# A change to a kernel

A Trainium2 kernel in raw Bass. Each change is traced through the code before it is run; then its result is given, and at the end why.

## The inputs

The reference program's inputs, by name, type and shape:

~~~text
L0_attn_x: float32 [16, 512, 128]
L0_attn_Wq: float32 [128, 128]
L0_attn_Wk: float32 [128, 128]
L0_attn_Wv: float32 [128, 128]
L0_attn_Wo: float32 [128, 128]
L0_attn_W_down_kv: float32 [128, 32]
L0_attn_W_up_k: float32 [32, 128]
L0_attn_W_up_v: float32 [32, 128]
L0_ffn_wq: float32 [128, 128]
L0_ffn_wk: float32 [128, 128]
L0_ffn_wv: float32 [128, 128]
L0_ffn_wo: float32 [128, 128]
L0_ffn_w_router: float32 [128, 8]
L0_ffn_wg: float32 [8, 128, 384]
L0_ffn_wu: float32 [8, 128, 384]
L0_ffn_wd: float32 [8, 384, 128]
L0_ffn_g1: float32 [128]
L0_ffn_g2: float32 [128]
~~~

## The kernel

This version passes the check below. Parts that the changes do not touch are left out, as marked.

~~~python
from contextlib import ExitStack
import numpy as np
import concourse.bass as bass
from concourse import mybir
F32 = mybir.dt.float32
BF16 = mybir.dt.bfloat16
I32 = mybir.dt.int32
ALU = mybir.AluOpType
ACT = mybir.ActivationFunctionType
AX = mybir.AxisListType
P = 128
BATCH, SEQ, D = 16, 512, 128
HEADS, HD = 16, 8
QT = SEQ // P
LATENT = 32
# ... lines 16 to 18 left out
CLAMP = 10000.0
SCALE = float(1.0 / (np.sqrt(np.float32(D)) + 1e-8))
LN_EPS, RMS_EPS = 1e-5, 1e-6
NEG = -3.0e38
DECAYED, CAUSAL = 1, 2
# ... lines 24 to 31 left out
Q_UP, K_DOWN, Q_DOWN, K_UP = range(4)
# ... lines 33 to 42 left out
def wait_apart(eng, passed, sem, value):
    wait(eng, sem, value)
    if not isinstance(value, int):
        eng.sem_inc(passed, 1)
def finishing(b, g, par, ka, kp):
    if g < 2:
        return (b - 1, g + 2, 1 - par, kp) if kp else None
    return (b, g - 2, par, ka) if ka else None
def flushed(b, g, par, ka, kp):
    if g < 3:
        return (b - 1, g + 1, 1 - par, kp) if kp else None
    return (b, 0, par, ka) if ka else None
def scored(b, g, par, ka, kp):
    if g == 0:
        return (b - 1, GROUPS - 1, 1 - par, kp) if kp else None
    return (b, g - 1, par, ka) if ka else None
def attention_program(nc, t, decayed, sems, bounded=None):
    batches = decayed + BATCH
    again = "" if decayed else "_again"
    def tensors_before(p, kind):
        return 4 * p if kind == DECAYED else 4 * decayed + 2 * (p - decayed)
    def max_loads(b, g, kind):
        s, n = GROUPS * b + g, GROUPS * decayed
# ... lines 66 to 68 left out
    def prep_chain(p, kind):
        return PREP_CHAIN[DECAYED] * (p if kind == DECAYED else decayed) + \
            (0 if kind == DECAYED else PREP_CHAIN[CAUSAL] * (p - decayed))
    def run_stream(eng, body):
        body(-1, 1, None, None, DECAYED if decayed else CAUSAL)
        for kind, first in ((DECAYED, 0), (CAUSAL, decayed)):
            if kind == DECAYED and not decayed:
# ... lines 76 to 89 left out
    with ctx:
# ... lines 91 to 108 left out
        ident = sb("ident", [P, P])
# ... lines 110 to 113 left out
        x_in = sb("x_in", [P, QT, D])
        xn = sb("xn", [P, QT, D])
        xr = sb("xr", [P, QT, D])
        x_t = sb("x_t", [P, SEQ])
        y = sb("y", [P, QT, D])
# ... lines 119 to 138 left out
        wq = {DECAYED: sb("wq_a", [P, D]), CAUSAL: sb("wq_f", [P, D])}
        wk = {DECAYED: sb("wk_a", [P, D]), CAUSAL: sb("wk_f", [P, D])}
        wv = {DECAYED: sb("wv_a", [P, D]), CAUSAL: sb("wv_f", [P, D])}
        wo = {DECAYED: sb("wo_a", [P, D]), CAUSAL: sb("wo_f", [P, D])}
# ... lines 143 to 145 left out
        squares = sb("squares", [P, 2])
# ... lines 147 to 151 left out
        bank = pb("bank", [P, SEQ])
        bank_bf = bank[:, :].bitcast(BF16)
        sp_passed, dve_passed, pool_passed = sem("sp_passed"), sem("dve_passed"), sem("pool_passed")
        consts_loaded = sem("consts_loaded")
        wkv_loaded = sem("wkv_loaded")
        dve_setup = sem("dve_setup")
        pool_setup = sem("pool_setup")
        fold_made = sem("fold_made")
        fold_taken = sem("fold_taken")
# ... lines 161 to 167 left out
        xn_ready = sem("xn_ready")
        xr_ready = sem("xr_ready")
# ... lines 170 to 174 left out
        v_made, v_taken = sem("v_made"), sem("v_taken")
# ... lines 176 to 186 left out
        max_rows_loaded = sem("max_rows_loaded")
        b_scored, b_exped, b_masked = sem("b_scored"), sem("b_exped"), sem("b_masked")
        pv_done, pv_taken = sem("pv_done"), sem("pv_taken")
        ot_made, ot_taken = sem("ot_made"), sem("ot_taken")
        inverse_ready = sem("inverse_ready")
        oo_made, oo_taken = sem("oo_made"), sem("oo_taken")
        y_made, y_taken = sem("y_made"), sem("y_taken")
        y_bn_done = sem("y_bn_done")
        y_moments_ready = sem("y_moments_ready")
        y_chain = sem("y_chain")
        y_normed = sem("y_normed")
        residual_loaded = sem("residual_loaded")
        y_ready = sem("y_ready")
        y_stored = sem("y_stored")
        block = ctx.enter_context(nc.Block())
        CONSTS = [(ident, t["ident"]), (g1, t["g1"].rearrange("(d a) -> d a", a=1)),
                  (wq[DECAYED], t["Wq"]), (wo[DECAYED], t["Wo"]),
                  (wq[CAUSAL], t["wq"]), (wk[CAUSAL], t["wk"]), (wv[CAUSAL], t["wv"]),
                  (wo[CAUSAL], t["wo"]), (grow, t["grow" if decayed else "cosines"]),
                  (shrink, t["shrink" if decayed else "sines"]),
                  (decay, t["decay"]), (causal, t["causal"])]
        wk_in, wv_in = xr[:, 0, :], xr[:, 1, :]
        up_k, up_v = xr[0:LATENT, 2, :], xr[0:LATENT, 3, :]
        down = y[:, 0, 0:LATENT]
        wkv, wkv_t = y[:, 1, :], y[:, 2, :]
# ... lines 212 to 218 stand in the diff
                sp.dma_start(dst[:, :], src).then_inc(consts_loaded, 16)
            wait_apart(sp, sp_passed, pool_setup, 2)
            wait_apart(sp, sp_passed, dve_setup, 2)
            for keys in (stacked(0, K_DOWN), stacked(1, K_DOWN), stacked(0, K_UP)):
                sp.dma_start(keys[MAX_ROW:MAX_ROW + 3, :, :],
                             ones3[:, :].unsqueeze(1).to_broadcast([3, HEADS, SEQ])).then_inc(ones_loaded, 16)
            wait_apart(sp, sp_passed, ones_loaded, 48)
            def load_max_rows(grp):
                b, g, par, kind = grp
                s = GROUPS * b + g
                wait_apart(sp, sp_passed, maxt_taken, s + 1)
                h = HEADS_PER_GROUP * g
                for q in (Q_UP, Q_DOWN)[:1 if kind == CAUSAL else 2]:
                    for i in range(3):
                        sp.dma_start(stacked(par, q)[MAX_ROW + i:MAX_ROW + i + 1, h:h + HEADS_PER_GROUP, :],
                                     max_t[HEADS_PER_GROUP * i:HEADS_PER_GROUP * (i + 1), :])\
                          .then_inc(max_rows_loaded, 16)
            def store_parts(p, kind, par, i):
                wait_apart(sp, sp_passed, part2_ready, tensors_before(p, kind) + i + 1)
                k = STACKS[kind][i]
                dst = t["scratch"][par, k].rearrange("h d n s -> (h d) n s")
                for first, end, part in Q_RUNS if k in (Q_UP, Q_DOWN) else K_RUNS:
                    n = end - first
                    src = parts[:, i, 0:n, :] if k in (Q_UP, Q_DOWN) else \
                        parts[:, i, part:part + 1, :].to_broadcast([P, n, SEQ])
                    sp.dma_start(dst[:, first:end, :], src).then_inc(parts_stored, 16)
            def load_stack(par, k, h0, h1, signal):
                src = t["scratch"][par, k, h0:h1].rearrange("h d n s -> (d n) h s")
                sp.dma_start(stacked(par, k)[0:TERM_ROWS, h0:h1, :], src).then_inc(signal, 16)
# ... lines 248 to 260 left out
            def body(b, par, ka, kp, kn):
                p, q = b + 1, b - 1
                if kn:
                    wait_apart(sp, sp_passed, xn_ready, p)
                    wait_apart(sp, sp_passed, y_ready, b - 1)
                    if kn == CAUSAL and decayed:
                        wait_apart(sp, sp_passed, y_stored, 16 * (p - decayed + 1))
                    src = t["x"][p] if kn == DECAYED else t["x1"][p - decayed]
                    sp.dma_start(x_in[:, :, :], src.rearrange("(t p) d -> p t d", p=P)).then_inc(x_loaded, 16)
                if kn == CAUSAL and ka == DECAYED:
                    wait_apart(sp, sp_passed, k_taken, decayed)
                    sp.dma_start(grow[:, :], t["cosines"]).then_inc(rope_loaded, 16)
                    sp.dma_start(shrink[:, :], t["sines"]).then_inc(rope_loaded, 16)
                if kp:
                    load_max_rows(scored(b, 0, par, ka, kp))
                if ka == DECAYED:
                    load_far(b, 1, par)
                if kn == CAUSAL:
                    wait_apart(sp, sp_passed, xn_ready, p + 1)
                    sp.dma_start(t["ln_x1"][p - decayed].rearrange("(t p) d -> p t d", p=P), xn[:, :, :])\
                      .then_inc(ln_stored, 16)
                if ka:
                    load_max_rows(scored(b, 1, par, ka, kp))
                if ka == DECAYED:
                    load_far(b, 2, par)
                if kp:
# ... lines 287 to 289 left out
                    if kp == CAUSAL:
                        wait_apart(sp, sp_passed, ln_stored, 16 * (q - decayed + 1))
                    src = t["x"][q] if kp == DECAYED else t["ln_x1"][q - decayed]
                    sp.dma_start(residual[:, :, :], src.rearrange("(t p) d -> p t d", p=P))\
                      .then_inc(residual_loaded, 16)
                if kn:
                    for i in range(len(STACKS[kn])):
                        store_parts(p, kn, 1 - par, i)
                if ka:
                    load_max_rows(scored(b, 2, par, ka, kp))
                if ka == DECAYED:
                    load_far(b, 3, par)
                if kn:
                    load_near(p, kn, 1 - par)
                if ka:
                    load_max_rows(scored(b, 3, par, ka, kp))
                if kn == DECAYED:
                    load_far(p, 0, 1 - par)
                if kp:
                    wait_apart(sp, sp_passed, y_ready, q + 1)
                    dst = t["x1"][q] if kp == DECAYED else t["h"][q - decayed]
                    sp.dma_start(dst.rearrange("(t p) d -> p t d", p=P), y[:, :, :]).then_inc(y_stored, 16)
            run_stream(sp, body)
            wait_apart(sp, sp_passed, y_stored, 16 * batches)
            wait_apart(sp, sp_passed, ln_stored, 16 * BATCH)
# ... lines 315 to 329 stand in the diff
                pe.wait_ge(dve_setup, 9)
                nc.tensor.matmul(score_a[1][0:1, 0:2], ones[:, :], squares[:, :], start=True, stop=True)\
                  .then_inc(squares_summed, 1)
                pe.wait_ge(dve_setup, 10)
            def score_for_max(b, par, kind, g, u):
                j, qt = divmod(u, QT)
                h, n = HEADS_PER_GROUP * g + j, 64 * b + UNITS * g + u
                wait(pe, a_maxed, n - 1)
                if g == 0 and u == 0:
                    pe.wait_ge(near_loaded, 16 * NEAR_LOADS * (b + 1))
                keys = SEQ if kind == DECAYED else P * (qt + 1)
                nc.tensor.matmul(score_a[u % 2][:, 0:keys], stacked(par, Q_UP)[:, h, P * qt:P * (qt + 1)],
                                 stacked(par, K_DOWN)[:, h, 0:keys], start=True, stop=True).then_inc(a_scored, 1)
            def score_minus_max(grp, u):
                b, g, par, kind = grp
                kt, j = divmod(u, HEADS_PER_GROUP)
                h, n = HEADS_PER_GROUP * g + j, 64 * b + UNITS * g + u
                wait(pe, b_exped, n - 1)
                if u == 0:
                    pe.wait_ge(max_rows_loaded, max_loads(b, g, kind))
                    if kind == DECAYED:
                        pe.wait_ge(far_loaded, 16 * FAR_LOADS * (GROUPS * b + g + 1))
                ps, cut = score_b[u % 2], P * (kt + 1)
                keys = slice(P * kt, cut)
                if kind == DECAYED:
# ... lines 355 to 359 left out
                else:
                    nc.tensor.matmul(ps[:, SEQ:2 * SEQ - P * kt], stacked(par, K_DOWN)[:, h, keys],
                                     stacked(par, Q_UP)[:, h, P * kt:SEQ], start=True, stop=True)\
                      .then_inc(b_scored, 1)
            def sum_values(grp, kt, m):
                b, g, par, kind = grp
                if m == 0:
                    pe.wait_ge(b_masked, 64 * b + UNITS * g + HEADS_PER_GROUP * (kt + 1))
                if kt == 0 and m == 0:
                    wait(pe, pv_taken, GROUPS * b + g)
                    pe.wait_ge(v_taken, b + 1)
                cut = P * (kt + 1)
                up = (P * kt, SEQ, cut if kind == DECAYED else 0)
                pieces = [up, (0, cut, 0)] if kind == DECAYED else [up]
                if m == len(pieces):
                    return
                first, end, at = pieces[m]
                for j in range(HEADS_PER_GROUP):
                    slot = HEADS_PER_GROUP * kt + j
                    last = nc.tensor.matmul(
                        heads_sum[32 * j:32 * j + HD + 1, first:end],
                        values[par][:, kt, HEADS_PER_GROUP * g + j, :],
                        probs[:, slot, at:at + end - first],
                        start=(kt == 0 and m == 0), stop=(kt == QT - 1 and m == len(pieces) - 1))
                if m == len(pieces) - 1:
# ... lines 385 to 391 stand in the diff
                for g in range(GROUPS):
                    now, before = finishing(b, g, par, ka, kp), flushed(b, g, par, ka, kp)
                    maxed = scored(b, g, par, ka, kp)
                    for u in range(UNITS):
                        if u == 4 and maxed:
                            s = GROUPS * maxed[0] + maxed[1]
                            take_bank(maxt_taken, s + 1)
                            pe.wait_ge(max_chain, 5 * (s + 1))
                            for qt in range(QT):
                                last = nc.tensor.transpose(
                                    bank_bf[0:3 * HEADS_PER_GROUP, P * qt:P * (qt + 1)],
                                    max_parts[:, qt, :, :].rearrange("p a j -> p (a j)"), ident_bf[:, :])
                            last.then_inc(maxt_made, 1)
                        if u == 9 and before:
                            s = GROUPS * before[0] + before[1]
                            take_bank(ot_taken, s + 1)
                            pe.wait_ge(pv_taken, s + 1)
                            for qt in range(QT):
                                last = nc.tensor.transpose(bank[:, P * qt:P * (qt + 1)],
                                                           heads_t[:, P * qt:P * (qt + 1)], ident[:, :])
                            last.then_inc(ot_made, 1)
                        if (g, u) == (0, 12) and kn:
                            take_bank(xt_taken, p + 1)
                            if kn == DECAYED:
                                pe.wait_ge(xn_ready, p + 1)
                            else:
                                pe.wait_ge(xr_ready, p - decayed + 1)
                            src = xn if kn == DECAYED else xr
                            for qt in range(QT):
                                last = nc.tensor.transpose(bank[:, P * qt:P * (qt + 1)], src[:, qt, :], ident[:, :])
                            last.then_inc(xt_made, 1)
                        if (g, u) == (0, 15) and kn:
                            take_bank(q_taken, p + 1)
                            pe.wait_ge(xt_taken, p + 1)
                            nc.tensor.matmul(bank[:, :], wq[kn][:, :], x_t[:, :], start=True, stop=True)\
                              .then_inc(q_made, 1)
                        if (g, u) == (1, 1) and kn == CAUSAL:
                            take_bank(qrot_taken, p - decayed + 1)
                            nc.tensor.matmul(bank[:, :], wq_rot[:, :, :].rearrange("p h d -> p (h d)"), x_t[:, :],
                                             start=True, stop=True).then_inc(qrot_made, 1)
                        if (g, u) == ((1, 1) if kn == DECAYED else (1, 12)) and kn:
                            take_bank(k_taken, p + 1)
                            nc.tensor.matmul(bank[:, :], wk[kn][:, :], x_t[:, :], start=True, stop=True)\
                              .then_inc(k_made, 1)
                        if (g, u) == (1, 15) and kn == CAUSAL:
                            take_bank(krot_taken, p - decayed + 1)
                            nc.tensor.matmul(bank[:, :], wk_rot[:, :, :].rearrange("p h d -> p (h d)"), x_t[:, :],
                                             start=True, stop=True).then_inc(krot_made, 1)
                        if (g, u) == (2, 12) and kn:
                            take_bank(v_taken, p + 1)
                            for kt in range(QT):
                                last = nc.tensor.matmul(bank[:, P * kt:P * (kt + 1)], x_t[:, P * kt:P * (kt + 1)],
                                                        wv[kn][:, :], start=True, stop=True)
                            last.then_inc(v_made, 1)
                        if (g, u) == (2, 15) and kp:
                            take_bank(oo_taken, q + 1)
                            pe.wait_ge(ot_taken, GROUPS * b)
                            for qt in range(QT):
                                last = nc.tensor.transpose(bank[:, P * qt:P * (qt + 1)],
                                                           o[:, qt, :, :].rearrange("p h d -> p (h d)"), ident[:, :])
                            last.then_inc(oo_made, 1)
                        if (g, u) == (3, 1) and kp:
                            take_bank(y_taken, q + 1)
                            pe.wait_ge(oo_taken, q + 1)
                            for qt in range(QT):
                                last = nc.tensor.matmul(bank[:, P * qt:P * (qt + 1)], o_t[:, P * qt:P * (qt + 1)],
                                                        wo[kp][:, :], start=True, stop=True)
                            last.then_inc(y_made, 1)
                        if ka:
                            score_for_max(b, par, ka, g, u)
                        if now:
                            score_minus_max(now, u)
                        if u in (1, 3, 5) and before:
                            n = (u + UNITS - 7) // 2
                            sum_values(before, n // 2, n % 2)
                        if u >= 7 and u % 2 and now:
                            sum_values(now, (u - 7) // 4, (u - 7) // 2 % 2)
# ... lines 469 to 478 stand in the diff
                    now, before = finishing(b, g, par, ka, kp), flushed(b, g, par, ka, kp)
                    maxed = scored(b, g, par, ka, kp)
                    for u in range(UNITS):
                        if (g, u) == (3, 3) and kp == DECAYED:
                            act.wait_ge(y_made, q + 1)
                            wait(act, y_stored, 16 * q)
                            nc.scalar.activation(y[:, :, :].rearrange("p t d -> p (t d)"), bank[:, :], ACT.Copy)\
                              .then_inc(y_taken, 1)
                        if now:
                            nb, ng, _, kind = now
                            kt = u // HEADS_PER_GROUP
                            wide = SEQ + P if kind == DECAYED else SEQ - P * kt
                            first = SEQ - P * (kt + 1) if kind == DECAYED else SEQ
                            act.wait_ge(b_scored, 64 * nb + UNITS * ng + u + 1)
                            wait(act, pv_done, 16 * nb + 4 * ng + kt - 3)
                            nc.scalar.activation(probs[:, u, 0:wide], score_b[u % 2][:, first:first + wide],
                                                 ACT.Exp).then_inc(b_exped, 1)
                        if u == 6 and before:
                            s = GROUPS * before[0] + before[1]
                            act.wait_ge(pv_done, QT * (s + 1))
                            wait(act, ot_made, s)
                            nc.scalar.activation(heads_t[:, :], heads_sum[:, :], ACT.Copy).then_inc(pv_taken, 1)
                        if u == 5 and maxed:
                            mb, mg, _, kind = maxed
                            s = GROUPS * mb + mg
                            act.wait_ge(maxt_made, s + 1)
                            if not (isinstance(mb, int) and s == 0):
                                kb = DECAYED if isinstance(mb, int) and s <= GROUPS * decayed else kind
                                act.wait_ge(max_rows_loaded, max_loads(mb, mg - 1, kb))
                            nc.scalar.activation(max_t[:, :], bank_bf[0:3 * HEADS_PER_GROUP, 0:SEQ], ACT.Copy)\
                              .then_inc(maxt_taken, 1)
                        if (g, u) == (0, 13) and kn:
# ... lines 511 to 513 left out
                            if kn == DECAYED:
                                nc.scalar.activation(x_t[:, :], bank[:, :], ACT.Copy).then_inc(xt_taken, 1)
                            else:
                                nc.scalar.activation(x_t[:, :], bank[:, :], ACT.Copy, scale=g1[:, 0:1])\
                                  .then_inc(xt_taken, 1)
                        if kn:
                            for i, (sg, su) in enumerate(SPLIT_AT[kn]):
                                n = tensors_before(p, kn) + i
                                if (g, u) == (sg, su):
                                    act.wait_ge(scaled_ready, n + 1)
                                    wait(act, parts_stored, 48 * tensors_before(p, kn))
                                    nc.scalar.activation(parts[:, i, 0, :], scaled[:, i, :], ACT.Copy)\
                                      .then_inc(part0_ready, 1)
                                if (g, u) == (sg, su + 2):
                                    act.wait_ge(rest_ready, n + 1)
                                    nc.scalar.activation(parts[:, i, 1, :], scaled[:, i, :], ACT.Copy)\
                                      .then_inc(part1_ready, 1)
                        if (g, u) == (2, 13) and kn:
                            act.wait_ge(v_made, p + 1)
                            wait(act, pv_done, 16 * b)
                            act.wait_ge(dve_setup, 8)
                            nc.scalar.activation(values[1 - par][:, :, :, 0:HD],
                                                 bank[:, :].rearrange("p (t h d) -> p t h d", t=QT, h=HEADS),
                                                 ACT.Copy).then_inc(v_taken, 1)
                        if (g, u) == (3, 0) and kp:
                            act.wait_ge(oo_made, q + 1)
                            act.wait_ge(v_made, min(p + 1, batches) if isinstance(p, int) else p + 1)
                            nc.scalar.activation(o_t[:, :], bank[:, :], ACT.Copy).then_inc(oo_taken, 1)
            run_stream(act, body)
        @block.vector
        def _(dve):
            def link(n, ins):
                ins.then_inc(dve_setup, 1)
                dve.wait_ge(dve_setup, n)
# ... lines 548 to 555 stand in the diff
                                    SCALE, None, ALU.mult)
            link(5, nc.vector.tensor_scalar(wq[CAUSAL][:, :], wq[CAUSAL][:, :], HD ** -0.5, None, ALU.mult))
            half = HD // 2
            for rot, w in ((wq_rot, wq[CAUSAL]), (wk_rot, wk[CAUSAL])):
                w3 = w[:, :].rearrange("p (h d) -> p h d", d=HD)
                nc.vector.tensor_scalar(rot[:, :, 0:half], w3[:, :, half:HD], -1.0, None, ALU.mult)
                last = nc.vector.tensor_copy(rot[:, :, half:HD], w3[:, :, 0:half])
            link(6, last)
            nc.vector.memset(heads_sum[:, :], 0.0)
            link(7, nc.vector.memset(values[0][:, :, :, :], 1.0))
            link(8, nc.vector.memset(values[1][:, :, :, :], 1.0))
            if decayed:
                nc.vector.memset(ones[:, :], 1.0)
                dve.wait_ge(fold_taken, 4)
                for i, w in enumerate((wq[DECAYED], wk[DECAYED])):
                    last = nc.vector.tensor_tensor_reduce(out=junk[:, i, 0:D], in0=w[:, :], in1=w[:, :], scale=1.0,
                                                          scalar=0.0, op0=ALU.mult, op1=ALU.add,
                                                          accum_out=squares[:, i:i + 1])
                link(9, last)
# ... lines 575 to 581 stand in the diff
                for g in range(GROUPS):
                    before = flushed(b, g, par, ka, kp)
                    for u in range(UNITS):
                        if (g, u) == (1, 3) and kn == CAUSAL:
                            dve.wait_ge(qrot_made, p - decayed + 1)
                            nc.vector.tensor_tensor(scaled[:, 2, :], bank[:, :], shrink[:, :], ALU.mult)\
                              .then_inc(qrot_taken, 1)
                        if (g, u) == (1, 3) and kn == DECAYED:
                            dve.wait_ge(k_made, p + 1)
                            nc.vector.tensor_tensor(scaled[:, 2, :], bank[:, :], shrink[:, :], ALU.mult)\
                              .then_inc(scaled_ready, 1)
                            nc.vector.tensor_tensor(scaled[:, 3, :], bank[:, :], grow[:, :], ALU.mult)\
                              .then_inc(scaled_ready, 1)
                            dve.wait_ge(scaled_ready, 4 * (p + 1))
                            dve.sem_inc(k_taken, 1)
                        if (g, u) == (3, 3) and kp == CAUSAL:
                            dve.wait_ge(y_made, q + 1)
                            wait(dve, y_stored, 16 * q)
                            dve.wait_ge(residual_loaded, 16 * (q + 1))
                            nc.vector.tensor_tensor(y[:, :, :].rearrange("p t d -> p (t d)"), bank[:, :],
                                                    residual[:, :, :].rearrange("p t d -> p (t d)"), ALU.add)\
                              .then_inc(y_taken, 1)
                        if ka:
                            j, qt = divmod(u, QT)
                            s = GROUPS * b + g
# ... lines 607 to 609 left out
                            if ka == DECAYED:
                                table, op, keys = decay[:, SEQ - P - P * qt:2 * SEQ - P - P * qt], ALU.mult, SEQ
                            else:
                                keys = P * (qt + 1)
                                table, op = causal[:, SEQ - keys:SEQ], ALU.add
# ... lines 615 to 627 left out
                        if (g, u) == (0, 7) and kn:
                            wait_apart(dve, dve_passed, chain_done, prep_chain(p, kn) + 2)
                            wait(dve, xt_made, p)
                            if kn == CAUSAL:
                                wait(dve, ln_stored, 16 * (p - decayed))
                                wait(dve, xr_ready, p - decayed)
# ... lines 634 to 637 left out
                        if u == 10 and before:
                            s = GROUPS * before[0] + before[1]
                            dve.wait_ge(ot_made, s + 1)
                            view = bank[:, :].rearrange("p (t j e) -> p t j e", t=QT, j=HEADS_PER_GROUP)
# ... lines 642 to 647 left out
                            nc.vector.tensor_tensor(o[:, :, h:h + HEADS_PER_GROUP, :], view[:, :, :, 0:HD],
                                                    inv.unsqueeze(3).to_broadcast([P, QT, HEADS_PER_GROUP, HD]),
                                                    ALU.mult).then_inc(ot_taken, 1)
                        if (g, u) == (1, 0) and kn:
                            dve.wait_ge(q_made, p + 1)
                            wait(dve, part2_ready, tensors_before(p, kn))
                            if kn == DECAYED:
                                nc.vector.tensor_tensor(scaled[:, 0, :], bank[:, :], grow[:, :], ALU.mult)\
                                  .then_inc(scaled_ready, 1)
                                nc.vector.tensor_tensor(scaled[:, 1, :], bank[:, :], shrink[:, :], ALU.mult)\
                                  .then_inc(scaled_ready, 1)
                                dve.wait_ge(scaled_ready, 4 * p + 2)
                                dve.sem_inc(q_taken, 1)
                            else:
                                if ka == DECAYED:
                                    dve.wait_ge(rope_loaded, 32)
                                nc.vector.tensor_tensor(scaled[:, 0, :], bank[:, :], grow[:, :], ALU.mult)\
                                  .then_inc(q_taken, 1)
                        if (g, u) == (1, 13) and kn == CAUSAL:
                            dve.wait_ge(k_made, p + 1)
                            nc.vector.tensor_tensor(scaled[:, 1, :], bank[:, :], grow[:, :], ALU.mult)\
                              .then_inc(k_taken, 1)
                        if (g, u) == (2, 0) and kn == CAUSAL:
                            dve.wait_ge(krot_made, p - decayed + 1)
                            nc.vector.tensor_tensor(scaled[:, 3, :], bank[:, :], shrink[:, :], ALU.mult)\
                              .then_inc(krot_taken, 1)
                        if kn:
                            for i, (sg, su) in enumerate(SPLIT_AT[kn]):
# ... lines 676 to 679 left out
                        if (g, u) == (3, 4) and kp == DECAYED:
# ... lines 681 to 688 left out
                        if (g, u) == (3, 8) and kp == DECAYED:
# ... lines 690 to 694 left out
                        if (g, u) == (3, 6) and kp == CAUSAL:
                            dve.wait_ge(y_taken, q + 1)
                            dve.sem_inc(y_ready, 1)
            run_stream(dve, body)
        @block.gpsimd
        def _(pool):
# ... lines 701 to 737 left out
            def body(b, par, ka, kp, kn):
                p, q = b + 1, b - 1
                for g in range(GROUPS):
                    now = finishing(b, g, par, ka, kp)
                    maxed = scored(b, g, par, ka, kp)
                    if maxed:
                        split_maxima(maxed)
                    for u in range(UNITS):
                        if now:
                            mask(now, u)
                        if (g, u) == (0, 2) and kn:
# ... lines 749 to 752 left out
                            nc.gpsimd.tensor_scalar(small[:, 0, :], var, LN_EPS, None, ALU.add).then_inc(chain_done, 1)
# ... lines 754 to 756 left out
                            if kn == CAUSAL:
# ... lines 758 to 764 left out
                                nc.gpsimd.tensor_scalar(small[:, 3, :], small[:, 2, :], RMS_EPS, None, ALU.add)\
# ... lines 766 to 769 left out
                        if (g, u) == (0, 7) and kn == CAUSAL:
# ... lines 771 to 773 left out
                            nc.gpsimd.tensor_tensor(xr[:, :, :], xn[:, :, :],
                                                    rms[:, :].unsqueeze(2).to_broadcast([P, QT, D]), ALU.mult)\
                              .then_inc(xr_ready, 1)
                        if (g, u) == (1, 3) and kn == CAUSAL:
                            wait_apart(pool, pool_passed, qrot_taken, p - decayed + 1)
                            nc.gpsimd.tensor_tensor(scaled[:, 0, :], scaled[:, 0, :], scaled[:, 2, :], ALU.add)\
                              .then_inc(scaled_ready, 1)
                        if (g, u) == (2, 1) and kn == CAUSAL:
                            wait_apart(pool, pool_passed, krot_taken, p - decayed + 1)
                            nc.gpsimd.tensor_tensor(scaled[:, 1, :], scaled[:, 1, :], scaled[:, 3, :], ALU.add)\
                              .then_inc(scaled_ready, 1)
                        if kn:
                            for i, (sg, su) in enumerate(SPLIT_AT[kn]):
# ... lines 787 to 790 left out
                        if (g, u) == (3, 4) and kp == DECAYED:
                            wait_apart(pool, pool_passed, y_moments_ready, q + 1)
                            nc.gpsimd.tensor_scalar(y_small[:, :], y_moments[:, :, 1], LN_EPS, None, ALU.add)\
# ... lines 794 to 797 left out
                        if (g, u) == (3, 8) and kp == DECAYED:
                            wait_apart(pool, pool_passed, y_normed, q + 1)
                            wait_apart(pool, pool_passed, residual_loaded, 16 * (q + 1))
                            nc.gpsimd.tensor_tensor(y[:, :, :], y[:, :, :], residual[:, :, :], ALU.add)\
                              .then_inc(y_ready, 1)
            run_stream(pool, body)
def experts_program(nc, t):
    ctx = ExitStack()
    with ctx:
# ... lines 807 to 814 left out
        w_down = sb("w_down", [P, EXPERTS, HC, D])
# ... lines 816 to 820 left out
        h_in = [sb(f"h_in{i}", [P, QT, D]) for i in range(2)]
        hn = sb("hn", [P, QT, D])
        h_t = [sb(f"h_t{i}", [P, SEQ]) for i in range(2)]
        x1 = [sb(f"x1_{i}", [P, QT, D]) for i in range(2)]
        gated = [sb(f"gated{i}", [P, SEQ]) for i in range(2)]
        hidden = [sb(f"hidden{i}", [P, HC, SEQ]) for i in range(2)]
        acc = [sb(f"acc{i}", [P, QT, D]) for i in range(2)]
# ... lines 828 to 845 left out
        down_ps = [pb(f"down_ps{i}", [P, QT, D]) for i in range(2)]
# ... lines 847 to 885 left out
        def _(sp):
            sp.dma_start(eye[:, :], t["ident"]).then_inc(weights_loaded, 16)
# ... lines 888 to 911 left out
        def _(pe):
            pe.wait_ge(weights_loaded, 16 * NW)
            def down(n, par, x):
# ... lines 915 to 922 left out
            def body(n, par, more):
                real = not (isinstance(n, int) and n < 0)
                for x in range(EXPERTS):
# ... lines 926 to 950 left out
                    if x > 0:
                        down(n, par, x - 1)
                if real:
                    down(n, par, EXPERTS - 1)
            run_groups(pe, body)
        @block.scalar
        def _(act):
            act.wait_ge(weights_loaded, 16 * NW)
            def body(n, par, more):
                real = not (isinstance(n, int) and n < 0)
                for x in range(EXPERTS):
                    if x == 2 and more:
                        act.wait_ge(ht_made, n + 2)
                        wait(act, down_made, EXPERTS * n)
                        nc.scalar.activation(h_t[1 - par][:, :], turn_ps[:, :], ACT.Copy, scale=g2[:, 0:1])\
# ... lines 966 to 980 left out
        def _(dve):
            dve.wait_ge(weights_loaded, 16 * NW)
            def body(n, par, more):
                real = not (isinstance(n, int) and n < 0)
                def add_up(x):
# ... lines 986 to 992 left out
                    for qt in range(QT):
                        last = nc.vector.scalar_tensor_tensor(
                            out=acc[par][:, qt, :], in0=down_ps[x % 2][:, qt, :], scalar=weight[par][:, qt, x:x + 1],
                            in1=(h_in if x == 0 else acc)[par][:, qt, :], op0=ALU.mult, op1=ALU.add)
                    last.then_inc(down_taken, 1)
                for x in range(EXPERTS):
# ... lines 999 to 1015 left out
                    if x == 6 and more:
# ... lines 1017 to 1027 left out
                        nc.vector.tensor_tensor(ties[:, :, :, :], ties[:, :, :, :], greater[:, :, :, :], ALU.add)\
# ... lines 1029 to 1072 left out
        def _(pool):
            nc.gpsimd.memset(half[:, :], -0.5).then_inc(half_ready, 1)
            wait_apart(pool, pool_passed, half_ready, 1)
            def body(n, par, more):
                real = not (isinstance(n, int) and n < 0)
                if more:
# ... lines 1079 to 1082 left out
                    nc.gpsimd.tensor_tensor(square[:, :], square[:, :], mom[:, :, 1], ALU.add).then_inc(rms_chain, 1)
                    wait_apart(pool, pool_passed, rms_chain, k + 2)
                    nc.gpsimd.tensor_scalar(square[:, :], square[:, :], RMS_EPS, None, ALU.add).then_inc(rms_chain, 1)
# ... lines 1086 to 1089 left out
                    nc.gpsimd.tensor_tensor(hn[:, :, :], h_in[1 - par][:, :, :],
                                            rms[:, :].unsqueeze(2).to_broadcast([P, QT, D]), ALU.mult)\
                      .then_inc(hn_ready, 1)
                if real:
                    wait_apart(pool, pool_passed, out_dve, 2 * (n + 1))
                    nc.gpsimd.tensor_scalar(small2[:, :], mom2[:, :, 1], LN_EPS, None, ALU.add).then_inc(out_chain, 1)
# ... lines 1096 to 1099 left out
                    nc.gpsimd.tensor_tensor(acc[par][:, :, :], acc[par][:, :, :], x1[par][:, :, :], ALU.add)\
                      .then_inc(out_ready, 1)
            run_groups(pool, body)
def clipped_attention_program(nc, t, sems):
    ctx = ExitStack()
    with ctx:
# ... lines 1106 to 1111 left out
        ident = sb("ident", [P, P])
        true_decay = sb("true_decay", [P, 2 * SEQ - P])
        wq, wk, wv, wo = (sb(name, [P, D]) for name in ("wq", "wk", "wv", "wo"))
        wkv = sb("wkv", [P, D])
        w_down = sb("w_down", [P, LATENT])
        up_k, up_v = sb("up_k", [LATENT, D]), sb("up_v", [LATENT, D])
        half = sb("half", [P, QT])
        x_in, xn, y, v = (sb(name, [P, QT, D]) for name in ("x_in", "xn", "y", "v"))
        x_t, q_t, sum_t, k_t, o_t = (sb(name, [P, SEQ]) for name in ("x_t", "q_t", "sum_t", "k_t", "o_t"))
        latent_t = sb("latent_t", [LATENT, SEQ])
# ... lines 1122 to 1125 left out
        o = sb("o", [P, QT, D])
# ... lines 1127 to 1130 left out
        latent_ps = pb("latent_ps", [LATENT, SEQ])
# ... lines 1132 to 1137 left out
        xn_ready = sem("xn_ready")
# ... lines 1139 to 1150 left out
        CONSTS = [(ident, t["ident"]), (true_decay, t["true_decay"]), (wq, t["Wq"]), (wk, t["Wk"]), (wv, t["Wv"]),
                  (wo, t["Wo"]), (w_down, t["Down"]), (up_k, t["Up_k"]), (up_v, t["Up_v"])]
# ... lines 1153 to 1160 left out
        def _(sp):
            for dst, src in CONSTS:
                sp.dma_start(dst[:, :], src).then_inc(consts_loaded, 16)
            sp.sem_inc(batch_free, 1)
# ... lines 1165 to 1182 left out
            def after(b):
# ... lines 1184 to 1187 left out
                sp.sem_inc(batch_free, 1)
# ... lines 1189 to 1191 left out
        def _(pe):
            pe.wait_ge(consts_loaded, 16 * len(CONSTS))
            pe.wait_ge(weights_added, 1)
            def before(b):
                pe.wait_ge(xn_ready, b + 1)
                for i in range(QT):
                    last = nc.tensor.transpose(turn_ps[:, P * i:P * (i + 1)], xn[:, i, :], ident[:, :])
# ... lines 1199 to 1201 left out
                nc.tensor.matmul(wide_ps[:, :], wkv[:, :], x_t[:, :], start=True, stop=True).then_inc(projected, 1)
# ... lines 1203 to 1206 left out
                nc.tensor.matmul(wide_ps[:, :], up_k[:, :], latent_t[:, :], start=True, stop=True)\
                  .then_inc(projected, 1)
                for i in range(QT):
                    last = nc.tensor.matmul(v_ps[:, P * i:P * (i + 1)], latent_t[:, P * i:P * (i + 1)], up_v[:, :],
                                            start=True, stop=True)
                last.then_inc(projected, 1)
            def head(b, h, n):
                pe.wait_ge(head_loaded, 48 * n + 48)
                for qt in range(QT):
# ... lines 1216 to 1219 left out
                    for kt in range(QT):
                        last = nc.tensor.transpose(turn_ps[:, P * kt:P * (kt + 1)], probs[:, P * kt:P * (kt + 1)],
                                                   ident[:, :])
# ... lines 1223 to 1228 left out
            def after(b):
                pe.wait_ge(o_loaded, 16 * b + 16)
                for i in range(QT):
                    last = nc.tensor.transpose(turn_ps[:, P * i:P * (i + 1)], o[:, i, :], ident[:, :])
# ... lines 1233 to 1240 left out
        def _(act):
            def before(b):
                act.wait_ge(turned, 2 * b + 1)
                nc.scalar.activation(x_t[:, :], turn_ps[:, :], ACT.Copy).then_inc(turn_taken, 1)
                flat_v = v[:, :, :].rearrange("p t d -> p (t d)")
                for i, (dst, src) in enumerate(((q_t[:, :], q_ps[:, :]), (sum_t[:, :], wide_ps[:, :]),
# ... lines 1247 to 1249 left out
                    nc.scalar.activation(dst, src, ACT.Copy).then_inc(projection_taken, 1)
            def head(b, h, n):
                for qt in range(QT):
# ... lines 1253 to 1256 left out
                    nc.scalar.activation(probs_t[:, :, :].rearrange("p t k -> p (t k)"), turn_ps[:, :], ACT.Copy)\
                      .then_inc(turned_taken, 1)
                act.wait_ge(head_summed, n + 1)
                nc.scalar.activation(o_h[:, :, :], o_ps[:, :, :], ACT.Copy).then_inc(head_taken, 1)
            def after(b):
                act.wait_ge(turned, 2 * b + 2)
                nc.scalar.activation(o_t[:, :], turn_ps[:, :], ACT.Copy).then_inc(turn_taken, 1)
                act.wait_ge(y_made, b + 1)
                nc.scalar.activation(y[:, :, :].rearrange("p t d -> p (t d)"), wide_ps[:, :], ACT.Copy)\
# ... lines 1266 to 1268 left out
        def _(dve):
            dve.wait_ge(consts_loaded, 16 * len(CONSTS))
            nc.vector.tensor_tensor(wkv[:, :], wk[:, :], wv[:, :], ALU.add).then_inc(weights_added, 1)
            dve.wait_ge(half_ready, 1)
            def normalise(dst, src, value, done):
                for i in range(QT):
                    last = nc.vector.bn_stats(bn[:, i, :], src[:, i, :])
# ... lines 1276 to 1281 left out
                for i in range(QT):
                    last = nc.vector.tensor_scalar(dst[:, i, :], src[:, i, :], mom[:, i, 0:1], rstd[:, i:i + 1],
# ... lines 1284 to 1288 left out
            def head(b, h, n):
                for qt in range(QT):
# ... lines 1291 to 1296 left out
                    nc.vector.tensor_scalar(probs[:, :], probs[:, :], -CLAMP, CLAMP, ALU.max, ALU.min)\
# ... lines 1298 to 1314 left out
            def after(b):
# ... lines 1316 to 1318 left out
                nc.vector.tensor_tensor(y[:, :, :], o[:, :, :], x_in[:, :, :], ALU.add).then_inc(y_ready, 1)
            each_batch(dve, before, head, after)
        @block.gpsimd
        def _(pool):
# ... lines 1323 to 1326 left out
            def deviation(value):
                wait_apart(pool, pool_passed, stats_ready, 2 * value)
                nc.gpsimd.tensor_scalar(small[:, :], mom[:, :, 1], LN_EPS, None, ALU.add).then_inc(chain_done, 1)
# ... lines 1330 to 1332 left out
def sandwich_kernel(nc, t):
    t["scratch"] = nc.dram_tensor("split_terms", (2, 4, HEADS, HD, TERMS, SEQ), BF16, kind="Internal").ap()
    for name in ("x1", "ln_x1", "h"):
        t[name] = nc.dram_tensor(f"kept_{name}", (BATCH, SEQ, D), F32, kind="Internal").ap()
    for name, shape in (("kept_q", (D, SEQ)), ("kept_k", (D, SEQ)), ("kept_v", (SEQ, D)), ("kept_o", (SEQ, D))):
        t[name] = nc.dram_tensor(name, shape, F32, kind="Internal").ap()
    with nc.sbuf_tensor("scores_bounded", [1, 1], I32) as bounded:
        sems = {}
        attention_program(nc, t, BATCH, sems, bounded)
        flag = nc.values_load(bounded[0:1, 0:1], skip_runtime_bounds_check_because="a comparison made it, 0 or 1")
# ... lines 1343 to 1346 left out
_NAMES = {"L0_attn_x": "x", "L0_attn_Wq": "Wq", "L0_attn_Wk": "Wk", "L0_attn_Wv": "Wv", "L0_attn_Wo": "Wo",
          "L0_attn_W_down_kv": "Down", "L0_attn_W_up_k": "Up_k", "L0_attn_W_up_v": "Up_v",
          "L0_ffn_wq": "wq", "L0_ffn_wk": "wk", "L0_ffn_wv": "wv", "L0_ffn_wo": "wo",
          "L0_ffn_w_router": "w_router", "L0_ffn_wg": "wg", "L0_ffn_wu": "wu", "L0_ffn_wd": "wd",
          "L0_ffn_g1": "g1", "L0_ffn_g2": "g2"}
def tables():
# ... lines 1353 to 1362 left out
    made = {
        "ident": np.eye(P), "decay": decay,
# ... lines 1365 to 1369 left out
def kernel(**inputs):
# ... lines 1371 to 1378 left out
    t["out"] = nc.dram_tensor("out_0", (BATCH, SEQ, D), F32, kind="ExternalOutput").ap()
# ... lines 1380 to 1382 left out
~~~

## The check

Each version is built for the chip and then run in the instruction-level simulator with its race detector on. The run must end, and the outputs must be finite and agree with the reference within bounds. A version can fail by a data race, a semaphore race, a deadlock, NaN or inf, wrong values, a read of memory that it has not written, or a refusal by the build. The simulator fills memory that was never written with NaN and refuses most reads of bytes that still belong to an earlier tile.

## Change 1, to the kernel above

~~~diff
--- before.py
+++ after.py
@@ -212,7 +212,7 @@
         down_t = y[0:LATENT, 3, :]
         @block.sync
         def _(sp):
-            for dst, src in ((wk_in, t["Wk"]), (wv_in, t["Wv"]), (up_k, t["Up_k"]), (up_v, t["Up_v"]),
+            for dst, src in () if not decayed else ((wk_in, t["Wk"]), (wv_in, t["Wv"]), (up_k, t["Up_k"]), (up_v, t["Up_v"]),
                              (down, t["Down"])):
                 sp.dma_start(dst, src).then_inc(wkv_loaded, 16)
             for dst, src in CONSTS:
@@ -315,15 +315,16 @@
         @block.tensor
         def _(pe):
             pe.wait_ge(consts_loaded, 16 * len(CONSTS))
-            pe.wait_ge(dve_setup, 3)
-            nc.tensor.transpose(bank[:, 0:P], wkv, ident[:, :]).then_inc(fold_made, 1)
-            pe.wait_ge(fold_taken, 1)
-            nc.tensor.matmul(bank[0:LATENT, 0:P], down, wkv_t, start=True, stop=True).then_inc(fold_made, 1)
-            pe.wait_ge(fold_taken, 2)
-            nc.tensor.matmul(bank[:, 0:P], down_t, up_k, start=True, stop=True).then_inc(fold_made, 1)
-            pe.wait_ge(fold_taken, 3)
-            nc.tensor.matmul(bank[:, 0:P], down_t, up_v, start=True, stop=True).then_inc(fold_made, 1)
-            pe.wait_ge(fold_taken, 4)
+            if decayed:
+                pe.wait_ge(dve_setup, 3)
+                nc.tensor.transpose(bank[:, 0:P], wkv, ident[:, :]).then_inc(fold_made, 1)
+                pe.wait_ge(fold_taken, 1)
+                nc.tensor.matmul(bank[0:LATENT, 0:P], down, wkv_t, start=True, stop=True).then_inc(fold_made, 1)
+                pe.wait_ge(fold_taken, 2)
+                nc.tensor.matmul(bank[:, 0:P], down_t, up_k, start=True, stop=True).then_inc(fold_made, 1)
+                pe.wait_ge(fold_taken, 3)
+                nc.tensor.matmul(bank[:, 0:P], down_t, up_v, start=True, stop=True).then_inc(fold_made, 1)
+                pe.wait_ge(fold_taken, 4)
             pe.wait_ge(dve_setup, 8)
             pe.wait_ge(ones_loaded, 48)
             if decayed:
@@ -385,7 +386,7 @@
                     last.then_inc(pv_done, 1)
             def body(b, par, ka, kp, kn):
                 p, q = b + 1, b - 1
-                free = [(ot_taken, 4 * b - 3) if kp else (v_taken, b + 1) if ka else (fold_taken, 4)]
+                free = [(ot_taken, 4 * b - 3) if kp else (v_taken, b + 1) if ka else (fold_taken, 4 if decayed else 0)]
                 def take_bank(taken, value):
                     wait(pe, *free[0])
                     free[0] = (taken, value)
@@ -469,10 +470,11 @@
             run_stream(pe, body)
         @block.scalar
         def _(act):
-            for n, (dst, src) in enumerate(((wkv_t, bank[:, 0:P]), (down_t, bank[0:LATENT, 0:P]),
-                                            (wk[DECAYED][:, :], bank[:, 0:P]), (wv[DECAYED][:, :], bank[:, 0:P]))):
-                act.wait_ge(fold_made, n + 1)
-                nc.scalar.activation(dst, src, ACT.Copy).then_inc(fold_taken, 1)
+            if decayed:
+                for n, (dst, src) in enumerate(((wkv_t, bank[:, 0:P]), (down_t, bank[0:LATENT, 0:P]),
+                                                (wk[DECAYED][:, :], bank[:, 0:P]), (wv[DECAYED][:, :], bank[:, 0:P]))):
+                    act.wait_ge(fold_made, n + 1)
+                    nc.scalar.activation(dst, src, ACT.Copy).then_inc(fold_taken, 1)
             def body(b, par, ka, kp, kn):
                 p, q = b + 1, b - 1
                 for g in range(GROUPS):
@@ -548,8 +550,11 @@
             link(1, nc.vector.memset(ones3[:, :], 1.0))
             nc.vector.memset(near[0][:, :, :, :].rearrange("p a h n -> p (a h n)").bitcast(F32), 0.0)
             link(2, nc.vector.memset(far[:, :, 0:HEADS // 2, :].rearrange("p a h n -> p a (h n)").bitcast(F32), 0.0))
-            dve.wait_ge(wkv_loaded, 16 * 5)
-            link(3, nc.vector.tensor_tensor(wkv, wk_in, wv_in, ALU.add))
+            if decayed:
+                dve.wait_ge(wkv_loaded, 16 * 5)
+                link(3, nc.vector.tensor_tensor(wkv, wk_in, wv_in, ALU.add))
+            else:
+                dve.sem_inc(dve_setup, 1)
             dve.wait_ge(consts_loaded, 16 * len(CONSTS))
             link(4, nc.vector.tensor_copy(ident_bf[:, :], ident[:, :]))
             nc.vector.tensor_scalar(wq[DECAYED][:, :], wq[DECAYED][:, :],
@@ -575,7 +580,7 @@
                 dve.wait_ge(squares_summed, 1)
                 link(10, nc.vector.tensor_copy(squares[0:1, :], score_a[1][0:1, 0:2]))
                 link(11, nc.vector.tensor_tensor(squares[0:1, 0:1], squares[0:1, 0:1], squares[0:1, 1:2], ALU.mult))
-                link(12, nc.vector.tensor_scalar(bounded[:, :], squares[0:1, 0:1], float((CLAMP / 2 / D) ** 2), None,
+                link(12, nc.vector.tensor_scalar(bounded[:, :], squares[0:1, 0:1], float((1e-3) ** 2), None,
                                                  ALU.is_lt))
             def body(b, par, ka, kp, kn):
                 p, q = b + 1, b - 1
~~~

### Trace

1. Hunks in the diff's order.
 - Hunk 1: in SP the five `wkv_loaded` DMAs (into `xr`, `y`) are issued only when `decayed` is nonzero.
 - Hunk 2: in PE the transpose and three fold matmuls into `bank`, with waits on `dve_setup` 3 and `fold_taken` 1 to 4, move under `if decayed`.
 - Hunk 3: the initial bank owner becomes `(fold_taken, 4 if decayed else 0)`.
 - Hunk 4: in ACT the four fold copies move under `if decayed`.
 - Hunk 5: DVE's `wkv_loaded` wait and `link(3, ...)` move under `if decayed`; otherwise `dve.sem_inc(dve_setup, 1)`.
 - Hunk 6: the `bounded` threshold goes from `(CLAMP / 2 / D) ** 2` (39.0625² = 1525.9) to 1e-6.

2. Hunk 1, syntax and effect. `for dst, src in () if not decayed else (...)` parses as a conditional iterable. With `decayed = 16` the same five DMAs are issued, total 80, matching `wait_ge(wkv_loaded, 16 * 5)`. With `decayed = 0` none is issued, and the only printed wait on `wkv_loaded` is also under `if decayed`. No count is left short.

3. The bytes the removed DMAs wrote, at `decayed = 0`: `xr[:, 0..1, :]`, `xr[0:LATENT, 2..3, :]` and parts of `y`. Could a later reader have depended on them? `wk_in`, `wv_in` are read by link 3 only; `up_k`, `up_v`, `down` by the fold matmuls only. All are skipped. `xr` is next written whole by Pool's `tensor_tensor(xr[:, :, :], xn...)` at (0, 7), and PE reads it after `xr_ready, p - decayed + 1` = 1. `y` is written whole by DVE at (3, 3) for CAUSAL before the store waits on `y_ready`. Nothing unwritten is read on these lines.

4. Fold products at `decayed = 0`: `wk[DECAYED]` and `wv[DECAYED]` stay unwritten, since CONSTS holds only `wq[DECAYED]` and `wo[DECAYED]`. Their readers are `wk[kn]`, `wv[kn]` in PE and the `tensor_tensor_reduce` over `wk[DECAYED]`. `run_stream` starts with `DECAYED if decayed else CAUSAL` and skips the DECAYED kind when `not decayed`, so `kn` is CAUSAL and the keys resolve to `wk_f`, `wv_f`, both in CONSTS. The reduce is under `if decayed`. DVE still scales `wq[DECAYED]`, which is loaded. `wkv_t` and `down_t` have no reader outside the fold.

5. PE at `decayed = 0`: `consts_loaded` 192 (12 entries), then `dve_setup` 8, then `ones_loaded` 48. Running DVE by hand: link 1 gives 1, link 2 gives 2 and waits for it, `sem_inc` gives 3, link 4 gives 4 and waits 4, then 5, 6, 7, 8. PE's wait for 8 is met exactly. Without the `sem_inc`, link 4 would hang at 3; it is present. SP waits for `dve_setup` 2, so `ones_loaded` can proceed independently. No cycle appears.

6. Can the `sem_inc` let a wait pass early? It is a sequencer operation that does not wait for engine work in flight, and the Trainium skill's PSUM page warns that such an increment is not a completion signal. Here it follows link 2's own `wait_ge(dve_setup, 2)`, so the value is already 2. The next wait is for 4 and needs link 4's attached increment as well. Nobody waits for 3 in this program, because PE's wait for 3 is under `if decayed`. SP's wait for 2 was satisfied by increment 2 already. No different increment can meet any printed wait.

7. Hunk 3, first trip `body(-1, 1, None, None, CAUSAL)`: `kp` and `ka` are None, so `free[0] = (fold_taken, 0)`. At (0, 12) `take_bank(xt_taken, 1)` calls `wait(pe, fold_taken, 0)`. The body of `wait` is left out; a semaphore at 0 meets 0 in any case, and other calls pass negative counts on the first trips (`n - 1` with n = 0). Does another engine use `bank` before that? The ACT fold reads are gone and DVE's first `bank` read comes at (1, 0) after `q_made` 1. The next take waits `xt_taken` 1. For b = 0, `free` is `(v_taken, 1)`; for b = 1, `(ot_taken, 1)`; for a middle b = 7, `(ot_taken, 25)`. These are unchanged, and `v_taken` 1 comes from body(-1) at (2, 13).

8. Hunk 4: removed ACT waits are `fold_made` 1 to 4. Did they carry the ordering of constants for ACT? ACT uses `scale=g1[:, 0:1]` when copying `x_t`. The wait beside it is in lines 511 to 513, left out. The bank data it copies comes from PE's transposes, signalled by `xt_made`, and PE had waited for all of `consts_loaded`. The order for `g1` therefore goes through the same signal as the data. Other early ACT work: `scaled` under `scaled_ready`, `values` under `v_made` and `dve_setup` 8. `probs` and `heads_sum` are first used in body(0), after PE's waits for `dve_setup` 8. These hold.

9. DVE without the `wkv_loaded` wait goes sooner to `consts_loaded` 192, which covers `ident`, `wq`, `wk`. `ident_bf` needs only `ident`. Link 3's result was not an input of links 4 to 8. `heads_sum` is memset before link 7; PE's `dve_setup` 8 still guards the matmuls into it.

10. With `decayed = 16` every fold instruction keeps its order: `dve_setup` 3 via link 3, `fold_made` and `fold_taken` 1 to 4. Indentation puts `pe.wait_ge(dve_setup, 8)` outside the `if`, as before.

11. Hunk 6. `bounded` is 1 only where the product of sums of squares is below 1e-6. Random weights of 0.02 would give roughly 6.55/128 = 0.05 for Wq and about 8.6e-3 for the folded K, product about 4e-4, so the flag is likely 0. The lines acting on the flag (1343 to 1346) are left out, but `clipped_attention_program` and the `_again` form with `decayed = 0` stand as the alternative. Is that path mathematically right? It applies `ALU.max, ALU.min` with ±CLAMP to the scores and uses fp32 operands. A stricter threshold only sends safe inputs to the general path, so values remain those of the reference either way.

12. Counts of the second program at `decayed = 0`: `tensors_before(p)` = 2p; `grow`, `shrink` load `cosines`, `sines` through CONSTS, so `rope_loaded` 32 is not needed (`ka == DECAYED` never holds). The x1 loads skip the `y_stored` wait (`and decayed`), as x1 comes from the clipped program. `y_stored` ends at 16 × 16 = 256 and `ln_stored` at 256, both matched by 16 CAUSAL trips. In ACT's max copy, `s <= GROUPS * decayed` holds only at s = 0, already excluded. These agree.

13. Weighing. No printed line of the change leaves a wait short, an unwritten read or an unordered bank use. The riskiest new access is the first `bank` transpose with no fold wait ahead of it; the absence of other `bank` users before `xt_made` closes it, with `xt_taken` guarding the next. The residual risk lies in the general path, now likely executed under the race detector, whose joining lines and parts are left out, and in its longer run. The forecast is a pass.

Verdict before the run: it passes the check (chance of passing: 77 in 100).

### Result

The version passed the check.

## Why change 1 passed

A near version failed with a data race:

~~~text
RaceCondition: Single-core race (core 0)
WRITE(xr_again) without proper synchronization with prior op READ(xr_again) which is PE instruction #19368, but this WRITE is only synchronized with PE instructions through #19365.
Prior Instruction I-17871 :  PE Matmult wait:S[fold_taken]>=2 out=[dt.float32@bank_again_set:[[512, 128], [1, 128]]] in=[dt.float32@xr_again_set+256:[[512, 32], [1, 128]], dt.float32@y_again_set+384:[[512, 32], [1, 128]]] start_tensor_calc=True stop_tensor_calc=True tile_size=(32, 128) tile_position=(0, 0)  update:S[fold_made]++1
[cut]
~~~

From that version to this one (the hunks that bear on the fault; 4 others are left out):

~~~diff
--- before.py
+++ after.py
@@ -316,13 +316,14 @@
         def _(pe):
             pe.wait_ge(consts_loaded, 16 * len(CONSTS))
-            pe.wait_ge(dve_setup, 3)
-            nc.tensor.transpose(bank[:, 0:P], wkv, ident[:, :]).then_inc(fold_made, 1)
-            pe.wait_ge(fold_taken, 1)
-            nc.tensor.matmul(bank[0:LATENT, 0:P], down, wkv_t, start=True, stop=True).then_inc(fold_made, 1)
-            pe.wait_ge(fold_taken, 2)
-            nc.tensor.matmul(bank[:, 0:P], down_t, up_k, start=True, stop=True).then_inc(fold_made, 1)
-            pe.wait_ge(fold_taken, 3)
-            nc.tensor.matmul(bank[:, 0:P], down_t, up_v, start=True, stop=True).then_inc(fold_made, 1)
-            pe.wait_ge(fold_taken, 4)
+            if decayed:
+                pe.wait_ge(dve_setup, 3)
+                nc.tensor.transpose(bank[:, 0:P], wkv, ident[:, :]).then_inc(fold_made, 1)
+                pe.wait_ge(fold_taken, 1)
+                nc.tensor.matmul(bank[0:LATENT, 0:P], down, wkv_t, start=True, stop=True).then_inc(fold_made, 1)
+                pe.wait_ge(fold_taken, 2)
+                nc.tensor.matmul(bank[:, 0:P], down_t, up_k, start=True, stop=True).then_inc(fold_made, 1)
+                pe.wait_ge(fold_taken, 3)
+                nc.tensor.matmul(bank[:, 0:P], down_t, up_v, start=True, stop=True).then_inc(fold_made, 1)
+                pe.wait_ge(fold_taken, 4)
             pe.wait_ge(dve_setup, 8)
             pe.wait_ge(ones_loaded, 48)
~~~

The easiest place to break was the reuse of `xr` in the `decayed = 0` program. `up_k` is `xr[0:LATENT, 2, :]`. The message's prior PE instruction waits `fold_taken>=2` and reads `xr_again_set+256` and `y_again_set+384`, which is exactly `matmul(bank[:, 0:P], down_t, up_k, ...)`.

The unordered writer is not named in full. It is likely Pool's `tensor_tensor(xr[:, :, :], xn[:, :, :], ...)` at (0, 7), which runs on the first trip because that program starts with CAUSAL. In the near version no printed line makes Pool or DVE wait for the folds before that write: `dve.wait_ge(fold_taken, 4)` stands under the later `if decayed:`. The message says the same: the write is ordered with PE only through #19365, while the read is #19368.

This version puts the four fold instructions under `if decayed:`, so the early readers of `xr_again` no longer exist.

In the `decayed = 16` program the DVE wait on `fold_taken` 4 stands, and the first `xr` write after SP's setup loads comes only after the DECAYED batches are prepared. The starting kernel has the same unguarded folds; likely its looser threshold kept the `_again` program from running, though the lines that use the flag are left out.

The rule, that a write must be ordered after earlier reads of the same bytes, comes from the message.

On a chip. No chip run of this version is shown, and a pass in the simulator leaves that open.

The trace in hindsight. Step 3 decided it. It says the `up_k` and `up_v` readers are "the fold matmuls only. All are skipped" and names Pool's (0, 7) write as the next writer of `xr`. It asked only about unwritten reads, so the write-after-read hazard that the removal takes away was closed without being named; step 13 put the main risk on `bank`.

Recounted: 12 CONSTS give 192, and `dve_setup` reaches 8.

Steps 8, 11 and 12 lean on left-out lines, and "x1 comes from the clipped program" is a guess. The pass settles the doubt of step 13 about the general path as far as this run executed it. The near message shows that the `_again` program did run there.

To carry over. When a changed branch condition makes a second instance of a program run, or run with its first phase skipped, check each setup read of a reused buffer against that buffer's first later writer, and find the wait that orders the two in that instance.
